# A change to a kernel

A Trainium2 kernel in raw Bass. Each change is traced through the code before it is run; then its result is given, and at the end why.

## The inputs

The reference program's inputs, by name, type and shape:

~~~text
x: float32 [16, 256, 256]
ctx_768: float32 [16, 256, 192]
L0_xattn_ln1_g: float32 [256]
L0_xattn_ln1_b: float32 [256]
L0_xattn_ln2_g: float32 [256]
L0_xattn_ln2_b: float32 [256]
L0_xattn_ln3_g: float32 [256]
L0_xattn_ln3_b: float32 [256]
L0_xattn_sa_wq: float32 [256, 1024]
L0_xattn_sa_wk: float32 [256, 1024]
L0_xattn_sa_wv: float32 [256, 1024]
L0_xattn_sa_wo: float32 [1024, 256]
L0_xattn_sa_bo: float32 [256]
L0_xattn_ca_wq: float32 [256, 1024]
L0_xattn_ca_wk: float32 [192, 1024]
L0_xattn_ca_wv: float32 [192, 1024]
L0_xattn_ca_wo: float32 [1024, 256]
L0_xattn_ca_bo: float32 [256]
L0_xattn_ff_w1: float32 [256, 2048]
L0_xattn_ff_b1: float32 [2048]
L0_xattn_ff_w2: float32 [1024, 256]
L0_xattn_ff_b2: float32 [256]
~~~

## The kernel

This version passes the check below. Parts that the changes do not touch are left out, as marked.

~~~python
from contextlib import ExitStack
import concourse.bass as bass
from concourse import mybir
F32 = mybir.dt.float32
F32R = mybir.dt.float32r
ACT = mybir.ActivationFunctionType
ALU = mybir.AluOpType
AX = mybir.AxisListType
P = 128
B, S, D = 16, 256, 256
DC = 192
H, DH = 16, 64
DA = H * DH
FF = 4 * D
KD = D // P
TT = S // P
PAIRS = H // 2
SLOTS = B * PAIRS
ATT = 2 * SLOTS
XW = TT * D
SCALE = float(DH) ** -0.5
EPS = 1e-5
CH = 1024
HC = CH // 2
NCH = 6
HALF = PAIRS // 2
HOLD = 8
QTR = 4
QUARTERS = (2, 5, 6, 7)
OWN = (slice(0, 64), slice(64, 128))
OTHER = (slice(64, 128), slice(0, 64))
K1, Q1, K2 = range(3)
COPIES = 4
AHEAD = 3
def sequence(n):
    return n if n < B else (n - HOLD) % B
class Slot:
    def __init__(self, c, count, per=1):
        self.c, self.count, self.per = c, count, per
    def has(self, k):
        return 0 <= k < self.count
    def wait(self, eng, sem, k, unit=1, short=0):
        if k > 0:
            eng.wait_ge(sem, k * unit - short)
    def x_cols(self, n, first=0, cols=XW):
        seq = sequence(n) if self.per == 1 else 2 * n
        start = seq % HOLD * XW + first
        return slice(start, start + cols)
def run_slots(first, last, count, body, per=1):
    for c in range(first, last):
        body(Slot(c, count, per))
def block_kernel(nc, x, ctxt, ln1_g, ln1_b, ln2_g, ln2_b, ln3_g, ln3_b, sa_wq, sa_wk, sa_wv, sa_wo,
                 sa_bo, ca_wq, ca_wk, ca_wv, ca_wo, ca_bo, ff_w1, ff_b1, ff_w2, ff_b2, out):
    ctx = ExitStack()
    with ctx:
        def sb(name, shape, dt=F32):
            return ctx.enter_context(nc.sbuf_tensor(name, shape, dt))
        def pb(name, shape):
            return ctx.enter_context(nc.psum_tensor(name, shape, F32))
        def sem(name):
            return ctx.enter_context(nc.semaphore(name))
        WA = sb("WA", [P, NCH, 2, CH], F32R)
        WB = sb("WB", [P, NCH, 2, CH], F32R)
        WO = sb("WO", [P, PAIRS, 2, D], F32R)
        XR = sb("XR", [P, HOLD * XW])
        QKS = sb("QKS", [P, 2, 4, S], F32R)
        HT = sb("HT", [P, 2, 2, KD, S], F32R)
        CT = sb("CT", [P, 2, 3, S], F32R)
        VR = sb("VR", [P, 2, TT, 2, 256], F32R)
        PT = sb("PT", [P, 2, 2 * TT * S])
        PH = sb("PH", [P, 2, 2 * TT * S], F32R)
        PL = sb("PL", [P, 2 * TT * S], F32R)
        RX = sb("RX", [P, 2, 2, 3, S], F32R)
        XN = sb("XN", [P, XW])
        HF = sb("HF", [P, XW])
        RB = sb("RB", [P, 2, S])
        VF = sb("VF", [P, S])
        ON = sb("ON", [P, 2, S])
        OT = sb("OT", [P, 2, TT * P], F32R)
        STG = sb("STG", [P, CH])
        IDN = sb("IDN", [P, P])
        BOUT = sb("BOUT", [P, D])
        LNG = sb("LNG", [P, 3, 2, KD])
        B1 = sb("B1", [P, 2 * FF // P])
        ST6 = sb("ST6", [P, 4, 6])
        MV = sb("MV", [P, 4, 2])
        VE = sb("VE", [P, 4])
        RSTD = sb("RSTD", [P, 4])
        MHALF = sb("MHALF", [P, 4])
        NM = sb("NM", [P, 4])
        DEN = sb("DEN", [P, 2, 4])
        RDEN = sb("RDEN", [P, 32])
        RDT = sb("RDT", [P, 2, 32])
        QKB = pb("QKB", [P, 512])
        VB = pb("VB", [P, 512])
        S1 = pb("S1", [P, 2, 512])
        PTB = pb("PTB", [P, 2, 512])
        PVB = pb("PVB", [P, 512])
        WOP = pb("WOP", [P, 512])
        DS = nc.dram_tensor("denominators", (4, 32, P), F32, kind="Internal").ap()
        def near(n):
            return (XN if n % 2 else HF)[:, :]
        def far(n):
            return (HF if n % 2 else XN)[:, :]
        HS = nc.dram_tensor("rows", (3, P, XW), F32, kind="Internal").ap()
        def raw(n, half):
            if half:
                return XR[:, (2 + n) * XW:(3 + n) * XW]
            if n < 4:
                return PT[:, n // 2, n % 2 * HC:(n % 2 + 1) * HC]
            return STG[:, 0:HC] if n == 4 else RB[:, :, :].rearrange("p a s -> p (a s)")
# ... lines 112 to 118 left out
        d_cx = sem("d_cx")
        d_hs = sem("d_hs")
        d_hl = sem("d_hl")
        d_fs = sem("d_fs")
        d_fl = sem("d_fl")
        d_dup = [sem(f"d_dup{n}") for n in range(2)]
        d_ds = [sem(f"d_ds{n}") for n in range(4)]
        d_rb = [sem(f"d_rb{n}") for n in range(2)]
# ... lines 127 to 130 left out
        s_pw = sem("s_pw")
# ... lines 132 to 150 left out
                self.act_hf = sem("act_hf")
# ... lines 152 to 160 left out
                self.dve_xn = sem("dve_xn")
                self.dve_th = sem("dve_th")
# ... lines 163 to 178 left out
            def __init__(self, n, W):
                self.n, self.W, self.cross = n, W, n == 1
            def h_passes(self, w, par):
                for k in range(KD):
                    for wp, ap in ((0, 0), (0, 1), (1, 0)):
                        yield self.W[:, w + k, wp, :], HT[:, par, ap, k, :]
            def kv_passes(self, w, par):
                if not self.cross:
                    yield from self.h_passes(w, par)
                    return
                for chunk, wp, tile in ((w, 0, 0), (w, 0, 2), (w, 1, 0), (w + 1, 0, 1), (w + 1, 1, 1)):
                    yield self.W[:, chunk, wp, :], CT[:, par, tile, :]
        attentions = (Attention(0, WA), Attention(1, WB))
        def pe_first_rows(e, k, bank):
            e.wait_ge(a.dve_xn, 1)
            for t in range(TT):
                last = e.transpose(bank[:, S + t * P:S + (t + 1) * P],
                                   XN[:, t * D + k * P:t * D + (k + 1) * P], IDN[:, :])
            last.then_inc(a.pe_h, 1)
        def pe_scores(e, sl):
            c = sl.c
            if sl.has(c):
                e.wait_ge(d_dup[c % 2], 16 * COPIES * (c // 2 + 1))
                sl.wait(e, a.act_exp, 2 * c)
                for i in range(2):
                    for qt in range(TT):
                        q = RX[:, c % 2, i, Q1, qt * P:(qt + 1) * P]
                        o = S1[:, i, qt * S:(qt + 1) * S]
                        e.matmul(o, q, RX[:, c % 2, i, K1, :], start=True, stop=False)
                        last = e.matmul(o, q, RX[:, c % 2, i, K2, :], start=False, stop=True)
                    last.then_inc(a.pe_s, 1)
        def pe_slot(e, sl):
# ... lines 211 to 268 left out
            if sl.has(c - 2):
# ... lines 270 to 283 left out
                last.then_inc(a.pe_pv, 1)
        def v_part(v, part):
            vr = VR[:, v // 2 % 2, v % 2, :, :]
            if part == 0:
                return vr.rearrange("p g (h d) -> p g h d", d=DH)[:, :, 0:4:3, :]
            return vr[:, :, DH:DH + P].rearrange("p g (h d) -> p g h d", d=DH)
        def act_first_rows(e, k, bank):
            e.wait_ge(a.pe_h, k + 1)
            e.activation(HF[:, k * S:(k + 1) * S], bank[:, S:2 * S], ACT.Identity,
                         bias=LNG[:, 0, 1, k:k + 1], scale=LNG[:, 0, 0, k:k + 1]).then_inc(a.act_hf, 1)
        def act_gain_bias(e, n, k):
            e.wait_ge(a.dve_th, n)
            h = near(n)[:, k * S:(k + 1) * S]
            e.activation(h, h, ACT.Identity, bias=LNG[:, n // B, 1, k:k + 1],
                         scale=LNG[:, n // B, 0, k:k + 1]).then_inc(a.act_hf, 1)
        def load_turned(e, dst, src, done, *parts):
            for q in parts:
                e.dma_start(dst[q * 32:(q + 1) * 32, :].rearrange("j (b f) -> j b f", b=4),
                            src[:, q * P:(q + 1) * P].rearrange("(b j) f -> j b f", b=4)).then_inc(done, 16)
        def act_load_rows(e, n, *parts):
            e.wait_ge(d_hs, 16 * n)
            e.wait_ge(a.pl_ht, 2 * n)
            if n >= B:
                e.wait_ge(a.pl_ct, 2 * (n - B + 1))
            load_turned(e, far(n), HS[0, :, :], d_hl, *parts)
        def act_load_ctx(e, n, *pieces):
            e.wait_ge(a.dve_th, n - 1)
            src = ctxt[sequence(n), :, :]
            for piece in pieces:
                k, part = divmod(piece, 4)
                col = k * P + (part - k * 2 * (part // 2)) * 32
                e.dma_start(near(n)[part * 32:(part + 1) * 32, k * S:(k + 1) * S].rearrange("j (g i) -> j g i", i=32),
                            src[:, col:col + 32].rearrange("(g j) i -> j g i", j=32)).then_inc(d_cx, 16)
        def act_slot(e, sl):
# ... lines 318 to 330 left out
                if pair in (3, 4):
                    act_gain_bias(e, seq + 1, pair - 3)
            if pair in (3, 4, 5) and sl.has(PAIRS * (seq + 2)) and seq + 2 >= B:
                act_load_ctx(e, seq + 2, *range(3 * (pair - 3), min(3 * (pair - 2), 8)))
            if sl.has(c):
                sl.wait(e, a.pe_t, c - 1)
                sl.wait(e, a.dve_rc, c - 1)
# ... lines 338 to 348 left out
                    e.wait_ge(d_dup[k % 2], 16 * COPIES * (k // 2))
                e.activation(QKS[:, k % 2, 0:2, :], QKB[:, :].rearrange("p (u s) -> p u s", u=2), ACT.Copy) \
                    .then_inc(a.act_hi, 1)
            if ATT - 3 <= c < ATT - 1:
                act_ffn_h(e, 0, c - ATT + 3)
            if sl.has(c - 1):
                s = c - 1
                sl.wait(e, a.pe_t, s + 1)
                sl.wait(e, a.pe_pv, s - 1)
                e.activation(PH[:, s % 2, :], PTB[:, :, :].rearrange("p i n -> p (i n)"), ACT.Copy) \
                    .then_inc(a.act_ph, 1)
            if prepares and pair == 1:
                act_load_rows(e, seq + 1, 2, 3)
        def dve_stats(e, sl, a, n, *tiles):
            for t in tiles or range(TT * sl.per):
                last = e.bn_stats(ST6[:, t, :], XR[:, sl.x_cols(n, t * D, D)])
                if t == TT * sl.per - 1:
                    last.then_inc(a.dve_st, 1)
        def dve_aggregate(e, sl, a, n):
            sl.wait(e, a.dve_st, n + 1)
            for t in range(TT * sl.per):
                last = e.bn_aggr(MV[:, t, :], ST6[:, t, :])
            last.then_inc(a.dve_mv, 1)
        def dve_normalize(e, sl, a, n, dest=None, tiles=()):
            sl.wait(e, a.pl_rs, n + 1)
            for t in tiles or range(TT * sl.per):
                rows = XR[:, sl.x_cols(n, t * D, D)]
                if dest is None:
                    to = XN[:, t * D:(t + 1) * D]
                else:
                    to = dest[t // TT].rearrange("p (a k t i) -> p t k a i", a=4, k=KD, t=TT)[:, t % TT]
                    rows = rows.rearrange("p (k a i) -> p k a i", a=4, k=KD)
                last = e.tensor_scalar(to, rows, MV[:, t, 0:1], RSTD[:, t:t + 1], ALU.subtract, ALU.mult)
                if t == TT * sl.per - 1:
                    last.then_inc(a.dve_xn, 1)
        def dve_turn_rows(e, n):
            e.wait_ge(d_hl, 64 * n)
            e.transpose(near(n).rearrange("p (g b j) -> p g b j", g=2 * TT, b=4),
                        far(n).rearrange("p (b g i) -> p g b i", b=4, g=2 * TT)).then_inc(a.dve_th, 1)
        def dve_turn_ctx(e, n):
            e.wait_ge(d_cx, 128 * (n - B + 1))
            e.wait_ge(a.pl_ht, 2 * n)
            e.transpose(far(n), near(n)).then_inc(a.dve_tc, 1)
        def dve_await_x(e, sl, n):
            if n < B:
                e.wait_ge(d_x[n % HOLD], 16 * (n // HOLD + 1))
            elif n < B + HOLD:
                sl.wait(e, a.dve_xo, sequence(n) + 1)
            else:
                e.wait_ge(d_x[n % HOLD], 16 * 3)
        def dve_p_low(e, s, i):
            cols = slice(i * TT * S, (i + 1) * TT * S)
            e.tensor_tensor(PL[:, cols], PTB[:, i, :], PH[:, s % 2, cols].bitcast(F32),
                            ALU.subtract).then_inc(a.dve_pl, 1)
        def dve_slot(e, sl):
            c = sl.c
# ... lines 405 to 433 left out
            if sl.has(c + AHEAD):
                k = c + AHEAD
                sl.wait(e, a.act_hi, k + 1)
                e.tensor_tensor(QKS[:, k % 2, 2:4, :], QKB[:, :].rearrange("p (u s) -> p u s", u=2),
                                QKS[:, k % 2, 0:2, :].bitcast(F32), ALU.subtract).then_inc(a.dve_lo, 1)
            if prepares and pair == 2:
                dve_turn_rows(e, seq + 1)
# ... lines 441 to 461 left out
        def pool_rstd(e, sl, a, n):
            tiles = TT * sl.per
            sl.wait(e, a.dve_mv, n + 1)
            e.tensor_scalar(VE[:, 0:tiles], MV[:, 0:tiles, 1], EPS, None, ALU.add).then_inc(a.pl_ve, 1)
            sl.wait(e, a.pl_ve, n + 1)
            e.tensor_tensor(RSTD[:, 0:tiles], VE[:, 0:tiles], MHALF[:, 0:tiles], ALU.pow).then_inc(a.pl_rs, 1)
        def pool_add_bias(e, sl, a, n, *tiles):
            sl.wait(e, a.dve_xn, n + 1)
            for t in tiles or range(TT * sl.per):
                xt = XR[:, sl.x_cols(n, t * D, D)]
                last = e.tensor_tensor(xt, xt, BOUT[:, :], ALU.add)
                if t == TT * sl.per - 1:
                    last.then_inc(a.pl_xb, 1)
        def pool_split_h(e, sl, n, k):
            sl.wait(e, a.act_hf, 2 * n + k + 1)
            if n > 1:
                sl.wait(e, a.pe_v, PAIRS * (n - 1))
                sl.wait(e, a.pe_qk, PAIRS * (n - 1))
            h = near(n)[:, k * S:(k + 1) * S]
            e.tensor_copy(HT[:, n % 2, 0, k, :], h).then_inc(a.pl_hh, 1)
            sl.wait(e, a.pl_hh, 2 * n + k + 1)
            e.tensor_tensor(HT[:, n % 2, 1, k, :], h, HT[:, n % 2, 0, k, :].bitcast(F32),
                            ALU.subtract).then_inc(a.pl_ht, 1)
        def pool_split_ctx(e, sl, n, k):
            m, par = n - B, n % 2
# ... lines 487 to 495 left out
            else:
                low = CT[64:128, par, 1, :]
                e.tensor_tensor(low, f[64:128], low.bitcast(F32), ALU.subtract).then_inc(a.pl_ct, 1)
                e.wait_ge(a.pl_ct, 2 * m + 2)
        def pool_split_wo(e, n, load, p):
            e.wait_ge(d_wst, 32 * load)
            k = PAIRS * n + p
            if n:
                e.wait_ge(a.pe_wo, SLOTS - PAIRS + p + 1)
            raw = STG[:, p % HALF * D:(p % HALF + 1) * D]
            e.tensor_copy(WO[:, p, 0, :], raw).then_inc(s_oh, 1)
            e.wait_ge(s_oh, k + 1)
            e.tensor_tensor(WO[:, p, 1, :], raw, WO[:, p, 0, :].bitcast(F32), ALU.subtract).then_inc(s_ow, 1)
        def pool_split_w(e, W, n, load, quarter, done):
            cols = slice(quarter * CH // QTR, (quarter + 1) * CH // QTR)
            k = QTR * (done + n) + quarter
            e.wait_ge(d_wst, 32 * load)
            if done == 0 and n < KD:
                e.tensor_scalar(STG[:, cols], STG[:, cols], SCALE, None, ALU.mult).then_inc(s_sc, 1)
                e.wait_ge(s_sc, k + 1)
            e.tensor_copy(W[:, n, 0, cols], STG[:, cols]).then_inc(s_ph, 1)
            e.wait_ge(s_ph, k + 1)
            e.tensor_tensor(W[:, n, 1, cols], STG[:, cols], W[:, n, 0, cols].bitcast(F32),
                            ALU.subtract).then_inc(s_pw, 1)
        def pool_weights(e, c):
            seq, pair = divmod(c, PAIRS)
# ... lines 522 to 540 left out
        def pool_slot(e, sl):
            c = sl.c
            seq, pair = divmod(c, PAIRS)
            prepares = c >= 0 and sl.has(PAIRS * (seq + 1))
            if sl.has(c):
                sl.wait(e, a.dve_vf, c + 1)
                sl.wait(e, a.pe_pv, c - c % 2 - 2)
                v = VF[:, :].rearrange("p (g h d) -> p g h d", g=2, d=DH)
                e.tensor_copy(v_part(c, 0), v).then_inc(a.pl_vh, 1)
                sl.wait(e, a.pl_vh, c + 1)
                e.tensor_tensor(v_part(c, 1), v, v_part(c, 0).bitcast(F32), ALU.subtract).then_inc(a.pl_v, 1)
            if pair == 7 and sl.has(PAIRS * (seq + 2)) and seq + 2 >= B:
                pool_split_ctx(e, sl, seq + 2, 0)
            if prepares:
                if pair == 0 and seq + 1 >= B:
                    pool_split_ctx(e, sl, seq + 1, 1)
                if pair in (3, 4):
                    pool_split_h(e, sl, seq + 1, pair - 3)
            pool_weights(e, c)
            if prepares and pair in (5, 6):
                if seq + 1 == B and pair == 5:
                    e.wait_ge(d_bo, 32)
                pool_add_bias(e, sl, a, seq + 1, pair - 5)
            if sl.has(c - 3):
                s = c - 3
                sl.wait(e, a.dve_ad, s + 1)
                e.wait_ge(d_rb[s % 2], 32 * (s // 2 + 1))
                e.tensor_tensor(ON[:, s % 2, :], ON[:, s % 2, :], RB[:, s % 2, :], ALU.mult).then_inc(a.pl_or, 1)
                sl.wait(e, a.pl_or, s + 1)
                sl.wait(e, a.pe_wo, s)
                e.tensor_copy(OT[:, 0, :], ON[:, s % 2, :]).then_inc(a.pl_oh, 1)
                sl.wait(e, a.pl_oh, s + 1)
                e.tensor_tensor(OT[:, 1, :], ON[:, s % 2, :], OT[:, 0, :].bitcast(F32),
                                ALU.subtract).then_inc(a.pl_o, 1)
            if pair == 5 and sl.has(PAIRS * (seq + 2)):
                pool_rstd(e, sl, a, seq + 2)
        NCK = B // 2
        FU = NCK * PAIRS
        CW = 2 * S
        class FfnStages:
            def __init__(self):
# ... lines 582 to 589 left out
                self.dve_mv = sem("dve_mv_f")
                self.dve_xn = sem("dve_xn_f")
                self.dve_th = sem("dve_th_f")
                self.dve_ch = sem("dve_ch_f")
                self.dve_ht = sem("dve_ht_f")
                self.dve_xo = sem("dve_xo_f")
                self.pl_ve = sem("pl_ve_f")
                self.pl_rs = sem("pl_rs_f")
                self.pl_xb = sem("pl_xb_f")
        fs = FfnStages()
        RXF = RX[:, :, :, :, :].rearrange("p r i u s -> p (r i u s)")
        FHT = ((RXF[:, 0:KD * CW], RXF[:, KD * CW:2 * KD * CW]), (PH[:, 0, :], PH[:, 1, :]))
        def rounded(chunk, part, k):
            return FHT[chunk % 2][part][:, k * CW:(k + 1) * CW]
        FH = HT[:, :, :, :, :].rearrange("p r a k s -> p (r a k s)") \
            .rearrange("p (r a s) -> p r a s", r=2, a=2)
        FG = PT[:, 0, :].rearrange("p (r s) -> p r s", r=2)
        FV = PT[:, 1, :].rearrange("p (r s) -> p r s", r=2)
        AG = (S1, PTB)
        OB = (QKB, VB)
        ROWS = (XN[:, :], HF[:, :])
        TURNED = (STG[:, 0:CW], STG[:, CW:2 * CW])
        def w1(k, part, col):
            return WA[:, 2 * k + col // CH, part, col % CH:col % CH + P]
        def w2(f, part):
            return WA[:, 4 + f // 4, part, (f % 4) * D:(f % 4 + 1) * D]
        def pe_ffn(e, sl):
            c = sl.c
            chunk, f = c // PAIRS, c % PAIRS
            if sl.has(c):
                if f == 0:
                    sl.wait(e, fs.dve_ht, KD * (chunk + 1))
                sl.wait(e, fs.dve_hf, c - 1)
                if c == 0:
                    e.wait_ge(s_pw, 2 * QTR * NCH)
                    e.wait_ge(a.act_exp, 2 * ATT)
                if c == 1:
                    e.wait_ge(a.dve_pl, 2 * ATT)
                for g in range(2):
                    n = 0
                    for k in range(KD):
                        for wp, ap in ((0, 0), (0, 1), (1, 0)):
                            last = e.matmul(AG[c % 2][:, g, :], w1(k, wp, g * FF + f * P),
                                            rounded(chunk, ap, k), start=n == 0, stop=n == 5)
                            n += 1
                last.then_inc(fs.pe_f1, 1)
            if sl.has(c - 1):
                s = c - 1
                f = s % PAIRS
                sl.wait(e, fs.dve_hl, s + 1)
                for t in range(2 * TT):
                    if f == 0 and t % 2 == 0:
                        sl.wait(e, fs.dve_xo, s, 1, PAIRS // 2 if t == 0 else 0)
                    for n, (hp, wp) in enumerate(((0, 0), (0, 1), (1, 0))):
                        last = e.matmul(OB[t // 2][:, (t % 2) * D:(t % 2 + 1) * D],
                                        FH[:, s % 2, hp, t * P:(t + 1) * P], w2(f, wp),
                                        start=f == 0 and n == 0 and t % 2 == 0,
                                        stop=f == PAIRS - 1 and n == 2, skip_group_check=True)
                last.then_inc(fs.pe_f2, 1)
        def act_ffn_h(e, chunk, k):
            e.wait_ge(fs.dve_th, 2 * (chunk + 1))
            e.activation(ROWS[k], ROWS[k], ACT.Identity, bias=LNG[:, 2, 1, k:k + 1],
                         scale=LNG[:, 2, 0, k:k + 1]).then_inc(fs.act_hf, 1)
        def act_ffn(e, sl):
            c = sl.c
            if sl.has(c):
                f = c % PAIRS
                sl.wait(e, fs.pe_f1, c + 1)
                sl.wait(e, fs.dve_hf, c - 1)
                if c == 0:
                    e.wait_ge(a.pe_t, ATT)
                e.activation(FG[:, c % 2, :], AG[c % 2][:, 1, :], ACT.Gelu,
                             bias=B1[:, PAIRS + f:PAIRS + f + 1]).then_inc(fs.act_g, 1)
            if c >= 0 and c % PAIRS == 5 and sl.has(c + PAIRS):
                for k in range(KD):
                    act_ffn_h(e, c // PAIRS + 1, k)
        def dve_ffn_turn(e, chunk, h):
            e.wait_ge(d_fl, 128 * (chunk + 1))
            for k in range(KD):
                last = e.transpose(ROWS[k][:, h * S:(h + 1) * S].rearrange("p (t b j) -> p t b j", t=TT, b=4),
                                   TURNED[h].rearrange("p (b k t i) -> p k t b i", b=4, k=KD, t=TT)[:, k])
            last.then_inc(fs.dve_th, 1)
        def dve_ffn_split(e, sl, chunk):
            for k in range(KD):
                sl.wait(e, fs.act_hf, KD * chunk + k + 1)
                if k == 0:
                    sl.wait(e, fs.pe_f1, PAIRS * (chunk - 1))
                e.tensor_copy(rounded(chunk, 0, k), ROWS[k]).then_inc(fs.dve_ch, 1)
                sl.wait(e, fs.dve_ch, KD * chunk + k + 1)
                e.tensor_tensor(rounded(chunk, 1, k), ROWS[k], rounded(chunk, 0, k).bitcast(F32),
                                ALU.subtract).then_inc(fs.dve_ht, 1)
        def dve_ffn(e, sl):
            c = sl.c
            chunk, f = c // PAIRS, c % PAIRS
            if c == 0:
                e.wait_ge(a.pe_t, ATT)
                e.wait_ge(a.pe_v, ATT)
                e.wait_ge(a.pe_qk, ATT)
            if sl.has(c):
                r = c % 2
                sl.wait(e, fs.act_g, c + 1)
                e.scalar_tensor_tensor(FV[:, r, :], AG[r][:, 0, :], B1[:, f:f + 1], FG[:, r, :],
                                       ALU.add, ALU.mult).then_inc(fs.dve_hf, 1)
                sl.wait(e, fs.dve_hf, c + 1)
                sl.wait(e, fs.pe_f2, c - 1)
                e.tensor_copy(FH[:, r, 0, :], FV[:, r, :]).then_inc(fs.dve_hh, 1)
                sl.wait(e, fs.dve_hh, c + 1)
                e.tensor_tensor(FH[:, r, 1, :], FV[:, r, :], FH[:, r, 0, :].bitcast(F32),
                                ALU.subtract).then_inc(fs.dve_hl, 1)
            if f == 0 and c > 0:
                sl.wait(e, fs.pe_f2, c)
                sl.wait(e, fs.pl_xb, chunk)
                for h in range(2):
                    cols = sl.x_cols(chunk - 1, h * XW)
                    e.tensor_tensor(XR[:, cols], OB[h][:, :], XR[:, cols], ALU.add) \
                        .then_inc(fs.dve_xo, PAIRS // 2)
            if sl.has(PAIRS * (chunk + 1)):
                if f == 1:
                    if chunk + 1 >= NCK // 2:
                        for r in (2 * chunk + 2, 2 * chunk + 3):
                            e.wait_ge(d_x[r % HOLD], 16 * 4)
                    dve_stats(e, sl, fs, chunk + 1)
                    dve_aggregate(e, sl, fs, chunk + 1)
                if f == 2:
                    dve_normalize(e, sl, fs, chunk + 1, ROWS)
                if f in (4, 5):
                    dve_ffn_turn(e, chunk + 1, f - 4)
                if f == 6:
                    dve_ffn_split(e, sl, chunk + 1)
        def pe_attention_slot(e, sl):
            pe_scores(e, sl)
            pe_slot(e, sl)
        def act_weights(e, n, half):
            e.wait_ge(d_wA[NCH * half + n], 16)
            e.activation(WA[:, n, 0, half * HC:(half + 1) * HC], raw(n, half), ACT.Copy,
                         scale=SCALE if n < KD else 1.0).then_inc(s_whi, 1)
        def dve_weights(e, n, half):
            cols = slice(half * HC, (half + 1) * HC)
            hi = WA[:, n, 0, cols].bitcast(F32)
            e.wait_ge(s_whi, NCH * half + n + 1)
            if n < KD:
                e.scalar_tensor_tensor(WA[:, n, 1, cols], raw(n, half), SCALE, hi, ALU.mult, ALU.subtract) \
                    .then_inc(s_wlo, 1)
            else:
                e.tensor_tensor(WA[:, n, 1, cols], raw(n, half), hi, ALU.subtract).then_inc(s_wlo, 1)
        def act_attention_slot(e, sl):
            act_slot(e, sl)
            if -2 <= sl.c <= 0:
                act_weights(e, 2 * sl.c + 4, 1)
                act_weights(e, 2 * sl.c + 5, 1)
            if sl.c == PAIRS * 2:
                e.wait_ge(d_sm, 16 * 5)
        def dve_attention_slot(e, sl):
            c = sl.c
            dve_slot(e, sl)
            if -2 <= c <= 0:
                dve_weights(e, 2 * c + 4, 1)
                dve_weights(e, 2 * c + 5, 1)
            if c == ATT - 11:
                e.wait_ge(a.dve_xo, B + HOLD + 2)
                dve_stats(e, zero_ffn, fs, 0, 0, 1)
            if c == ATT - 10:
                dve_stats(e, zero_ffn, fs, 0, 2, 3)
            if c == ATT - 9:
                dve_aggregate(e, zero_ffn, fs, 0)
            if c == ATT - 8:
                e.wait_ge(a.pl_ht, 4 * B)
                e.wait_ge(a.pl_ct, 2 * B)
                dve_normalize(e, zero_ffn, fs, 0, ROWS, (0, 1))
            if c == ATT - 7:
                dve_normalize(e, zero_ffn, fs, 0, ROWS, (2, 3))
            if ATT - 5 <= c < ATT - 3:
                dve_ffn_turn(e, 0, c - ATT + 5)
            if c == ATT - 1:
                dve_ffn_split(e, zero_ffn, 0)
        def pool_attention_slot(e, sl):
            pool_slot(e, sl)
            if sl.c == ATT - 9:
                pool_rstd(e, zero_ffn, fs, 0)
        def ffn(eng, slot, first=0):
            run_slots(first, FU + 1, FU, lambda sl: slot(eng, sl), per=2)
# ... lines 771 to 773 left out
        def _(e):
            xv = x.rearrange("b (t p) d -> p b t d", p=P)
            ov = out.rearrange("b (t p) d -> p b t d", p=P)
            XV = XR[:, :].rearrange("p (b t d) -> p b t d", b=HOLD, t=TT)
            def load_gains(n, *gain_and_bias):
                for m, v in enumerate(gain_and_bias):
                    e.dma_start(LNG[:, n, m, :], v.rearrange("(k p) -> p k", p=P),
                                allow_slow_non_contiguous=True).then_inc(d_g1 if n == 0 else d_sm, 16)
            def load_x(src, b):
                e.dma_start(XV[:, b % HOLD, :, :], src[:, b, :, :]).then_inc(d_x[b % HOLD], 16)
            def save_x(b):
                e.dma_start(ov[:, b, :, :], XV[:, b % HOLD, :, :]).then_inc(d_sv[b % HOLD], 16)
            def load_weights(n, half):
                w, k = (sa_wq, sa_wk, sa_wv)[n // KD], n % KD
                e.dma_start(raw(n, half), w[k * P:(k + 1) * P, half * HC:(half + 1) * HC]) \
                    .then_inc(d_wA[NCH * half + n], 16)
            load_x(xv, 0)
            for n in range(NCH):
# ... lines 792 to 795 left out
            def stage(src, dst=STG[:, :]):
                h = P // 2
                for part, rows in ((slice(0, h), src[0]), (slice(h, P), src[1])):
                    e.dma_start(dst[part], rows).then_inc(d_wst, 16)
            def stage_rows(w):
                v = w.rearrange("(g p) n -> p g n", p=P)
                stage((v[0:P // 2], v[P // 2:P]), STG[:, :].rearrange("p (g n) -> p g n", n=D))
            def store_rows(n):
                e.wait_ge(a.dve_xn, n + 1)
                if n > 1:
                    e.wait_ge(d_hl, 64 * (n - 1))
                e.dma_start(HS[0, :, :], near(n)).then_inc(d_hs, 16)
            def store_ffn_rows(chunk):
                e.wait_ge(fs.dve_xn, chunk + 1)
                if chunk:
                    e.wait_ge(d_fl, 128 * chunk)
                for h in range(2):
                    e.dma_start(HS[1 + h, :, :], ROWS[h]).then_inc(d_fs, 16)
            def load_ffn_rows(chunk):
                e.wait_ge(d_fs, 32 * (chunk + 1))
                if chunk:
                    e.wait_ge(fs.dve_th, 2 * chunk)
                else:
                    e.wait_ge(s_pw, 2 * QTR * NCH)
                for h in range(2):
                    load_turned(e, TURNED[h], HS[1 + h, :, :], d_fl, 0, 1, 2, 3)
            half = DA // 2
            def copy_ring(k):
                r, done = k % 2, d_dup[k % 2]
                e.wait_ge(a.dve_lo, k + 1)
                if k >= 2:
                    e.wait_ge(a.pe_s, 2 * (k - 1))
                for i in range(2):
                    e.dma_start(RX[OWN[i], r, i, :, :].bitcast(F32), QKS[OWN[i], r, 0:3, :].bitcast(F32)) \
                        .then_inc(done, 16)
                    e.dma_start(RX[OTHER[i], r, i, K1:Q1 + 1, :].bitcast(F32), QKS[OWN[i], r, 0:4:3, :].bitcast(F32)) \
                        .then_inc(done, 16)
            def save_den(s):
                e.wait_ge(a.dve_rt, s + 1)
                if s >= 4:
                    e.wait_ge(d_rb[s % 2], 32 * ((s - 4) // 2 + 1))
                e.dma_start(DS[s % 4, :, :].rearrange("j (b r) -> b j r", b=4),
                            RDT[:, s % 2, :]).then_inc(d_ds[s % 4], 16)
            def spread_den(s):
                e.wait_ge(d_ds[s % 4], 16 * (s // 4 + 1))
                if s >= 2:
                    e.wait_ge(a.pl_or, s - 1)
                for i in range(2):
                    e.dma_start(RB[OWN[i], s % 2, :],
                                DS[s % 4, TT * i:TT * (i + 1), :].rearrange("t p -> (t p)").partition_broadcast(P // 2)) \
                        .then_inc(d_rb[s % 2], 16)
            def stage_cross(n):
                w, k = (ca_wq, ca_wk, ca_wv)[n // 2], n % 2
                if n % 2 == 0:
                    stage((w[0:P // 2, :], w[P // 2:P, :]))
                elif n == 1:
                    stage((w[P:P + P // 2, :], w[P + P // 2:2 * P, :]))
                else:
                    stage((w[P:DC, :], w[P:DC, :]))
            def stage_ffn(n):
                if n < 4:
                    w = ff_w1[n // 2 * P:(n // 2 + 1) * P, n % 2 * CH:(n % 2 + 1) * CH]
                    stage((w[0:P // 2, :], w[P // 2:P, :]))
                else:
                    stage_rows(ff_w2[(n - 4) * half:(n - 3) * half, :])
            def spill(c):
                seq, pair = divmod(c, PAIRS)
                n = seq - 1
                if n < 0 or n % B >= HOLD:
                    return
                b = sequence(n)
                if pair == 5:
                    e.wait_ge(a.dve_xo, n + 1)
                    save_x(b)
                if pair == 7:
                    e.wait_ge(d_sv[b % HOLD], 16 * (n // B + 1))
                    load_x(xv if n < B else ov, (b + HOLD) % B)
            def weights(c):
# ... lines 874 to 877 left out
                if c == 0:
                    e.wait_ge(s_wlo, NCH)
                    stage_rows(sa_wo[0:half, :])
                if c == 1:
                    e.dma_start(BOUT[:, :], sa_bo.partition_broadcast(P)).then_inc(d_bo, 16)
                if 2 <= c < HOLD:
                    e.wait_ge(s_wlo, 2 * NCH)
                    load_x(xv, c)
                if c == 3:
# ... lines 887 to 892 left out
                if c == PAIRS + 4:
                    e.dma_start(B1[:, :], ff_b1.rearrange("(k p) -> p k", p=P),
                                allow_slow_non_contiguous=True).then_inc(d_sm, 16)
                if pair == 1 and 1 <= seq <= NCH:
                    if seq == 1:
                        e.wait_ge(s_ow, PAIRS)
                    else:
                        e.wait_ge(s_pw, QTR * (seq - 1))
                    stage_cross(seq - 1)
                if c == PAIRS * (NCH + 1) + 1:
                    e.wait_ge(s_pw, QTR * NCH)
                    stage_rows(ca_wo[0:half, :])
                if c == SLOTS - PAIRS - 1:
                    e.wait_ge(a.pl_xb, B)
                    e.dma_start(BOUT[:, :], ca_bo.partition_broadcast(P)).then_inc(d_bo, 16)
                if c == SLOTS + 1:
                    e.wait_ge(s_ow, PAIRS + HALF)
                    stage_rows(ca_wo[half:, :])
                if pair == 1 and B + 1 <= seq <= B + NCH:
                    if seq == B + 1:
                        e.wait_ge(s_ow, 2 * PAIRS)
                    else:
                        e.wait_ge(s_pw, QTR * (NCH + seq - B - 1))
                    stage_ffn(seq - B - 1)
                if pair == 0 and 0 <= seq < 2 * B - 1:
                    store_rows(seq + 1)
                if c == ATT - 6:
                    store_ffn_rows(0)
                if c == ATT - 5:
                    load_ffn_rows(0)
                if c == ATT - PAIRS:
                    e.wait_ge(a.pl_xb, 2 * B)
                    e.dma_start(BOUT[:, :], ff_b2.partition_broadcast(P)).then_inc(d_bo, 16)
            for c in range(-AHEAD, ATT + 2):
                if c >= 2:
                    spread_den(c - 2)
                if 1 <= c <= ATT:
                    save_den(c - 1)
                if 0 <= c - 1 + AHEAD < ATT and c - 1 >= -AHEAD:
                    copy_ring(c - 1 + AHEAD)
                weights(c)
                spill(c)
            for chunk in range(NCK):
                if chunk + 1 < NCK:
                    store_ffn_rows(chunk + 1)
                    load_ffn_rows(chunk + 1)
                e.wait_ge(fs.dve_xo, PAIRS * (chunk + 1))
                for b in (2 * chunk, 2 * chunk + 1):
                    save_x(b)
# ... lines 942 to 948 left out
        def _(e):
            e.memset(IDN[:, :], 0.0).then_inc(s_id0, 1)
            e.memset(MHALF[:, :], -0.5).then_inc(s_ini, 1)
            e.wait_ge(s_id0, 1)
            e.affine_select(out=IDN[:, :], in_=IDN[:, :], compare_op=ALU.not_equal, fill=1.0, base=0,
                            pattern=[[-1, P]], channel_multiplier=1).then_inc(s_id, 1)
            e.wait_ge(s_ini, 1)
            pool_rstd(e, zero, a, 0)
            pool_split_h(e, zero, 0, 0)
            pool_split_h(e, zero, 0, 1)
            pool_rstd(e, zero, a, 1)
            run_slots(0, ATT + 3, ATT, lambda sl: pool_attention_slot(e, sl))
            e.wait_ge(d_bo, 48)
            pool_add_bias(e, zero_ffn, fs, 0)
            for chunk in range(1, NCK):
                pool_rstd(e, zero_ffn, fs, chunk)
                pool_add_bias(e, zero_ffn, fs, chunk)
        @block.scalar
        def _(e):
            for n in range(KD):
                act_weights(e, n, 0)
            e.wait_ge(d_g1, 16 * 2)
            act_first_rows(e, 0, VB)
            act_first_rows(e, 1, PVB)
            for n in range(KD, NCH):
                act_weights(e, n, 0)
            run_slots(-AHEAD, ATT + 1, ATT, lambda sl: act_attention_slot(e, sl))
            for j in range(2):
                act_slot(e, Slot(ATT + 1 + j, ATT))
                act_ffn(e, Slot(j, FU, 2))
            ffn(e, act_ffn, 2)
        @block.vector
        def _(e):
            for r in range(2):
                for i in range(2):
                    e.memset(RX[OTHER[i], r, i, K2, :].bitcast(F32), 0.0).then_inc(s_ring, 1)
            e.memset(RDEN[:, :], 1.0).then_inc(s_ring, 1)
            dve_await_x(e, zero, 0)
            dve_stats(e, zero, a, 0)
            dve_aggregate(e, zero, a, 0)
            dve_normalize(e, zero, a, 0)
            for n in range(NCH):
                dve_weights(e, n, 0)
            run_slots(-AHEAD, ATT + 1, ATT, lambda sl: dve_attention_slot(e, sl))
            for j in range(3):
                dve_slot(e, Slot(ATT + 1 + j, ATT))
                dve_ffn(e, Slot(j, FU, 2))
            e.wait_ge(a.dve_xo, 2 * B)
            ffn(e, dve_ffn, 3)
        @block.tensor
        def _(e):
            e.wait_ge(s_id, 1)
            pe_first_rows(e, 0, VB)
            pe_first_rows(e, 1, PVB)
            e.wait_ge(s_ring, 4)
            run_slots(-AHEAD, ATT, ATT, lambda sl: pe_attention_slot(e, sl))
            for j in range(4):
                pe_slot(e, Slot(ATT + j, ATT))
                pe_ffn(e, Slot(j, FU, 2))
            ffn(e, pe_ffn, 4)
_INS = ['x', 'ctx_768', 'L0_xattn_ln1_g', 'L0_xattn_ln1_b', 'L0_xattn_ln2_g', 'L0_xattn_ln2_b',
# ... lines 1010 to 1013 left out
def kernel(**inputs):
# ... lines 1015 to 1020 left out
    for name in _INS:
        a = _np.ascontiguousarray(inputs[name])
        arrays[f"in_{name}_dram"] = a
        args.append(nc.dram_tensor(f"in_{name}_dram", a.shape, _mybir.dt.from_np(a.dtype),
                                   kind="ExternalInput").ap())
    args.append(nc.dram_tensor("out_dram", (B, S, D), F32, kind="ExternalOutput").ap())
# ... lines 1027 to 1030 left out
~~~

## The check

Each version is built for the chip and then run in the instruction-level simulator with its race detector on. The run must end, and the outputs must be finite and agree with the reference within bounds. A version can fail by a data race, a semaphore race, a deadlock, NaN or inf, wrong values, a read of memory that it has not written, or a refusal by the build. The simulator fills memory that was never written with NaN and refuses most reads of bytes that still belong to an earlier tile. The race detector takes semaphore waits and drains, with what follows from them, as order. Queue order serves between TensorE's matmuls and transposes, except in the row-tile case below; on another engine it does not order a compute instruction's write after an earlier compute instruction's read, whatever the distance. It also counts as data races, when nothing orders them, two engines on one PSUM bank and 32-partition quadrant, reads included; two matmuls from different row tiles of one tiling mode into one bank and quadrant; and two Pool instructions in which different Q7 cores both read or both write the same 16 partitions, the cores being counted from each operand's start partition. A wait on an engine's compute instruction covers its earlier compute instructions. Most reads of SBUF or PSUM bytes last written under another tensor's name are refused, padding included.

## Change 1, to the kernel above

~~~diff
--- before.py
+++ after.py
@@ -119,8 +119,8 @@
         d_cx = sem("d_cx")
         d_hs = sem("d_hs")
         d_hl = sem("d_hl")
-        d_fs = sem("d_fs")
-        d_fl = sem("d_fl")
+        d_fs = [sem(f"d_fs{n}") for n in range(2)]
+        d_fl = [sem(f"d_fl{n}") for n in range(2)]
         d_dup = [sem(f"d_dup{n}") for n in range(2)]
         d_ds = [sem(f"d_ds{n}") for n in range(4)]
         d_rb = [sem(f"d_rb{n}") for n in range(2)]
@@ -331,7 +331,7 @@
                 if pair in (3, 4):
                     act_gain_bias(e, seq + 1, pair - 3)
             if pair in (3, 4, 5) and sl.has(PAIRS * (seq + 2)) and seq + 2 >= B:
-                act_load_ctx(e, seq + 2, *range(3 * (pair - 3), min(3 * (pair - 2), 8)))
+                act_load_ctx(e, seq + 2, *((0,), (3,), (6, 7))[pair - 3])
             if sl.has(c):
                 sl.wait(e, a.pe_t, c - 1)
                 sl.wait(e, a.dve_rc, c - 1)
@@ -349,8 +349,11 @@
                     e.wait_ge(d_dup[k % 2], 16 * COPIES * (k // 2))
                 e.activation(QKS[:, k % 2, 0:2, :], QKB[:, :].rearrange("p (u s) -> p u s", u=2), ACT.Copy) \
                     .then_inc(a.act_hi, 1)
-            if ATT - 3 <= c < ATT - 1:
-                act_ffn_h(e, 0, c - ATT + 3)
+            if ATT - 8 <= c < ATT - 4:
+                load_ffn_rows(e, 0, 2 * (c - ATT + 8) + 1)
+            if c == ATT - 2:
+                act_ffn_h(e, 0, 0)
+                act_ffn_h(e, 0, 1)
             if sl.has(c - 1):
                 s = c - 1
                 sl.wait(e, a.pe_t, s + 1)
@@ -359,6 +362,8 @@
                     .then_inc(a.act_ph, 1)
             if prepares and pair == 1:
                 act_load_rows(e, seq + 1, 2, 3)
+            if pair in (3, 4) and sl.has(PAIRS * (seq + 2)) and seq + 2 >= B:
+                act_load_ctx(e, seq + 2, *((1, 2), (4, 5))[pair - 3])
         def dve_stats(e, sl, a, n, *tiles):
             for t in tiles or range(TT * sl.per):
                 last = e.bn_stats(ST6[:, t, :], XR[:, sl.x_cols(n, t * D, D)])
@@ -379,7 +384,7 @@
                     to = dest[t // TT].rearrange("p (a k t i) -> p t k a i", a=4, k=KD, t=TT)[:, t % TT]
                     rows = rows.rearrange("p (k a i) -> p k a i", a=4, k=KD)
                 last = e.tensor_scalar(to, rows, MV[:, t, 0:1], RSTD[:, t:t + 1], ALU.subtract, ALU.mult)
-                if t == TT * sl.per - 1:
+                if sl.per == 2 and t % TT == TT - 1 or t == TT * sl.per - 1:
                     last.then_inc(a.dve_xn, 1)
         def dve_turn_rows(e, n):
             e.wait_ge(d_hl, 64 * n)
@@ -466,7 +471,7 @@
             sl.wait(e, a.pl_ve, n + 1)
             e.tensor_tensor(RSTD[:, 0:tiles], VE[:, 0:tiles], MHALF[:, 0:tiles], ALU.pow).then_inc(a.pl_rs, 1)
         def pool_add_bias(e, sl, a, n, *tiles):
-            sl.wait(e, a.dve_xn, n + 1)
+            sl.wait(e, a.dve_xn, (n + 1) * sl.per)
             for t in tiles or range(TT * sl.per):
                 xt = XR[:, sl.x_cols(n, t * D, D)]
                 last = e.tensor_tensor(xt, xt, BOUT[:, :], ALU.add)
@@ -590,8 +595,8 @@
                 self.dve_mv = sem("dve_mv_f")
                 self.dve_xn = sem("dve_xn_f")
                 self.dve_th = sem("dve_th_f")
-                self.dve_ch = sem("dve_ch_f")
-                self.dve_ht = sem("dve_ht_f")
+                self.s_hh = sem("s_hh_f")
+                self.s_ht = sem("s_ht_f")
                 self.dve_xo = sem("dve_xo_f")
                 self.pl_ve = sem("pl_ve_f")
                 self.pl_rs = sem("pl_rs_f")
@@ -618,7 +623,7 @@
             chunk, f = c // PAIRS, c % PAIRS
             if sl.has(c):
                 if f == 0:
-                    sl.wait(e, fs.dve_ht, KD * (chunk + 1))
+                    sl.wait(e, fs.s_ht, KD * (chunk + 1))
                 sl.wait(e, fs.dve_hf, c - 1)
                 if c == 0:
                     e.wait_ge(s_pw, 2 * QTR * NCH)
@@ -646,6 +651,15 @@
                                         start=f == 0 and n == 0 and t % 2 == 0,
                                         stop=f == PAIRS - 1 and n == 2, skip_group_check=True)
                 last.then_inc(fs.pe_f2, 1)
+        def load_ffn_rows(e, chunk, *parts):
+            for part in parts:
+                h, q = divmod(part, 4)
+                e.wait_ge(d_fs[h], 16 * (chunk + 1))
+                if chunk:
+                    e.wait_ge(fs.dve_th, 2 * chunk)
+                else:
+                    e.wait_ge(s_pw, 2 * QTR * NCH)
+                load_turned(e, TURNED[h], HS[1 + h, :, :], d_fl[h], q)
         def act_ffn_h(e, chunk, k):
             e.wait_ge(fs.dve_th, 2 * (chunk + 1))
             e.activation(ROWS[k], ROWS[k], ACT.Identity, bias=LNG[:, 2, 1, k:k + 1],
@@ -660,11 +674,11 @@
                     e.wait_ge(a.pe_t, ATT)
                 e.activation(FG[:, c % 2, :], AG[c % 2][:, 1, :], ACT.Gelu,
                              bias=B1[:, PAIRS + f:PAIRS + f + 1]).then_inc(fs.act_g, 1)
-            if c >= 0 and c % PAIRS == 5 and sl.has(c + PAIRS):
+            if c >= 0 and c % PAIRS == 6 and sl.has(c + PAIRS):
                 for k in range(KD):
                     act_ffn_h(e, c // PAIRS + 1, k)
         def dve_ffn_turn(e, chunk, h):
-            e.wait_ge(d_fl, 128 * (chunk + 1))
+            e.wait_ge(d_fl[h], 64 * (chunk + 1))
             for k in range(KD):
                 last = e.transpose(ROWS[k][:, h * S:(h + 1) * S].rearrange("p (t b j) -> p t b j", t=TT, b=4),
                                    TURNED[h].rearrange("p (b k t i) -> p k t b i", b=4, k=KD, t=TT)[:, k])
@@ -674,10 +688,19 @@
                 sl.wait(e, fs.act_hf, KD * chunk + k + 1)
                 if k == 0:
                     sl.wait(e, fs.pe_f1, PAIRS * (chunk - 1))
-                e.tensor_copy(rounded(chunk, 0, k), ROWS[k]).then_inc(fs.dve_ch, 1)
-                sl.wait(e, fs.dve_ch, KD * chunk + k + 1)
+                e.tensor_copy(rounded(chunk, 0, k), ROWS[k]).then_inc(fs.s_hh, 1)
+                sl.wait(e, fs.s_hh, KD * chunk + k + 1)
                 e.tensor_tensor(rounded(chunk, 1, k), ROWS[k], rounded(chunk, 0, k).bitcast(F32),
-                                ALU.subtract).then_inc(fs.dve_ht, 1)
+                                ALU.subtract).then_inc(fs.s_ht, 1)
+        def pool_ffn_split(e, chunk):
+            for k in range(KD):
+                e.wait_ge(fs.act_hf, KD * chunk + k + 1)
+                if k == 0 and chunk > 1:
+                    e.wait_ge(fs.pe_f1, PAIRS * (chunk - 1))
+                e.tensor_copy(rounded(chunk, 0, k), ROWS[k]).then_inc(fs.s_hh, 1)
+                e.wait_ge(fs.s_hh, KD * chunk + k + 1)
+                e.tensor_tensor(rounded(chunk, 1, k), ROWS[k], rounded(chunk, 0, k).bitcast(F32),
+                                ALU.subtract).then_inc(fs.s_ht, 1)
         def dve_ffn(e, sl):
             c = sl.c
             chunk, f = c // PAIRS, c % PAIRS
@@ -711,11 +734,10 @@
                     dve_stats(e, sl, fs, chunk + 1)
                     dve_aggregate(e, sl, fs, chunk + 1)
                 if f == 2:
+                    sl.wait(e, fs.s_ht, KD * (chunk + 1))
                     dve_normalize(e, sl, fs, chunk + 1, ROWS)
                 if f in (4, 5):
                     dve_ffn_turn(e, chunk + 1, f - 4)
-                if f == 6:
-                    dve_ffn_split(e, sl, chunk + 1)
         def pe_attention_slot(e, sl):
             pe_scores(e, sl)
             pe_slot(e, sl)
@@ -745,26 +767,26 @@
             if -2 <= c <= 0:
                 dve_weights(e, 2 * c + 4, 1)
                 dve_weights(e, 2 * c + 5, 1)
-            if c == ATT - 11:
+            if c == ATT - 16:
                 e.wait_ge(a.dve_xo, B + HOLD + 2)
                 dve_stats(e, zero_ffn, fs, 0, 0, 1)
-            if c == ATT - 10:
+            if c == ATT - 15:
                 dve_stats(e, zero_ffn, fs, 0, 2, 3)
-            if c == ATT - 9:
+            if c == ATT - 14:
                 dve_aggregate(e, zero_ffn, fs, 0)
-            if c == ATT - 8:
+            if c == ATT - 11:
                 e.wait_ge(a.pl_ht, 4 * B)
                 e.wait_ge(a.pl_ct, 2 * B)
                 dve_normalize(e, zero_ffn, fs, 0, ROWS, (0, 1))
-            if c == ATT - 7:
+            if c == ATT - 10:
                 dve_normalize(e, zero_ffn, fs, 0, ROWS, (2, 3))
-            if ATT - 5 <= c < ATT - 3:
-                dve_ffn_turn(e, 0, c - ATT + 5)
+            if ATT - 4 <= c < ATT - 2:
+                dve_ffn_turn(e, 0, c - ATT + 4)
             if c == ATT - 1:
                 dve_ffn_split(e, zero_ffn, 0)
         def pool_attention_slot(e, sl):
             pool_slot(e, sl)
-            if sl.c == ATT - 9:
+            if sl.c == ATT - 13:
                 pool_rstd(e, zero_ffn, fs, 0)
         def ffn(eng, slot, first=0):
             run_slots(first, FU + 1, FU, lambda sl: slot(eng, sl), per=2)
@@ -805,20 +827,12 @@
                 if n > 1:
                     e.wait_ge(d_hl, 64 * (n - 1))
                 e.dma_start(HS[0, :, :], near(n)).then_inc(d_hs, 16)
-            def store_ffn_rows(chunk):
-                e.wait_ge(fs.dve_xn, chunk + 1)
-                if chunk:
-                    e.wait_ge(d_fl, 128 * chunk)
-                for h in range(2):
-                    e.dma_start(HS[1 + h, :, :], ROWS[h]).then_inc(d_fs, 16)
-            def load_ffn_rows(chunk):
-                e.wait_ge(d_fs, 32 * (chunk + 1))
-                if chunk:
-                    e.wait_ge(fs.dve_th, 2 * chunk)
-                else:
-                    e.wait_ge(s_pw, 2 * QTR * NCH)
-                for h in range(2):
-                    load_turned(e, TURNED[h], HS[1 + h, :, :], d_fl, 0, 1, 2, 3)
+            def store_ffn_rows(chunk, *hs):
+                for h in hs:
+                    e.wait_ge(fs.dve_xn, 2 * chunk + h + 1)
+                    if chunk:
+                        e.wait_ge(d_fl[h], 64 * chunk)
+                    e.dma_start(HS[1 + h, :, :], ROWS[h]).then_inc(d_fs[h], 16)
             half = DA // 2
             def copy_ring(k):
                 r, done = k % 2, d_dup[k % 2]
@@ -893,7 +907,7 @@
                 if c == PAIRS + 4:
                     e.dma_start(B1[:, :], ff_b1.rearrange("(k p) -> p k", p=P),
                                 allow_slow_non_contiguous=True).then_inc(d_sm, 16)
-                if pair == 1 and 1 <= seq <= NCH:
+                if pair == 0 and 1 <= seq <= NCH:
                     if seq == 1:
                         e.wait_ge(s_ow, PAIRS)
                     else:
@@ -908,24 +922,24 @@
                 if c == SLOTS + 1:
                     e.wait_ge(s_ow, PAIRS + HALF)
                     stage_rows(ca_wo[half:, :])
-                if pair == 1 and B + 1 <= seq <= B + NCH:
+                if pair == 0 and B + 1 <= seq <= B + NCH:
                     if seq == B + 1:
                         e.wait_ge(s_ow, 2 * PAIRS)
                     else:
                         e.wait_ge(s_pw, QTR * (NCH + seq - B - 1))
                     stage_ffn(seq - B - 1)
-                if pair == 0 and 0 <= seq < 2 * B - 1:
-                    store_rows(seq + 1)
-                if c == ATT - 6:
-                    store_ffn_rows(0)
-                if c == ATT - 5:
-                    load_ffn_rows(0)
                 if c == ATT - PAIRS:
                     e.wait_ge(a.pl_xb, 2 * B)
                     e.dma_start(BOUT[:, :], ff_b2.partition_broadcast(P)).then_inc(d_bo, 16)
             for c in range(-AHEAD, ATT + 2):
                 if c >= 2:
                     spread_den(c - 2)
+                if c % PAIRS == 0 and 0 <= c < ATT - PAIRS:
+                    store_rows(c // PAIRS + 1)
+                if c in (ATT - 10, ATT - 9):
+                    store_ffn_rows(0, c - ATT + 10)
+                if ATT - 8 <= c < ATT - 4:
+                    load_ffn_rows(e, 0, 2 * (c - ATT + 8))
                 if 1 <= c <= ATT:
                     save_den(c - 1)
                 if 0 <= c - 1 + AHEAD < ATT and c - 1 >= -AHEAD:
@@ -934,8 +948,8 @@
                 spill(c)
             for chunk in range(NCK):
                 if chunk + 1 < NCK:
-                    store_ffn_rows(chunk + 1)
-                    load_ffn_rows(chunk + 1)
+                    store_ffn_rows(chunk + 1, 0, 1)
+                    load_ffn_rows(e, chunk + 1, *range(8))
                 e.wait_ge(fs.dve_xo, PAIRS * (chunk + 1))
                 for b in (2 * chunk, 2 * chunk + 1):
                     save_x(b)
@@ -962,6 +976,7 @@
             pool_add_bias(e, zero_ffn, fs, 0)
             for chunk in range(1, NCK):
                 pool_rstd(e, zero_ffn, fs, chunk)
+                pool_ffn_split(e, chunk)
                 pool_add_bias(e, zero_ffn, fs, chunk)
         @block.scalar
         def _(e):
~~~

### Trace

1. Hunks in order.
- `d_fs` and `d_fl` become pairs, one per half.
- ctx pieces are issued as (0), (1,2), (3), (4,5), (6,7).
- ACT issues odd parts of the chunk 0 FFN load at slots ATT-8..ATT-5, and both `act_ffn_h` calls are now at ATT-2.
- FFN `dve_xn` counts 2 per chunk, and `pool_add_bias` waits `(n + 1) * sl.per`.
- `dve_ch`/`dve_ht` become `s_hh`/`s_ht`. Chunk 0 is split by DVE, later chunks by Pool into PH or RX.
- ACT's later `act_ffn_h` moves to f 6, and the DVE turn waits `d_fl[h]` at 64 per chunk.
- Chunk 0 stats, aggregate, rstd and normalize come earlier, the turns one slot later.
- SP: `store_ffn_rows` goes by half, staging moves to pair 0, and `store_rows` moves ahead of `save_den`.

2. Do the ctx pieces still total 8? 1+2+1+2+2 = 8, so 128 per sequence on `d_cx`, matching `128 * (n - B + 1)`. Each call waits `a.dve_th` at n-1. Closed.

3. FFN `dve_xn`: with per 2 the condition holds at t=1 and t=3. Chunk 0's tiles (0,1) give 1 and (2,3) give 2; chunk 1 gives 3 and 4. The store of half h waits `2 * chunk + h + 1`, and `dest[t // TT]` puts tiles 0,1 in ROWS[0] and 2,3 in ROWS[1]. The bias add of chunk 1 waits 4. With per 1 the count is as before. Closed.

4. Are ST6, MV and RSTD free for the earlier stats? The last attention rstd is n=31, Pool slot 237. ATT-16 is slot 240. The stats overwrite ST6 after DVE's normalize waited `pl_rs`, which follows `dve_mv`, if that normalize precedes them; its call is in left-out `dve_slot`. The aggregate at 242 overwrites MV: `dve_turn_rows(31)` in that slot's `dve_slot` comes first and waits `d_hl`, which follows `d_hs` and SP's wait on `dve_xn` at 32. The normalize reads of MV and RSTD are therefore finished. Pool's rstd at 243 waits `dve_mv`. The XR rows are guarded by `dve_xo` at 26. Closed on the printed lines.

5. Normalize at 245 and 246 writes XN and HF. It waits `pl_ht` 64 (Pool slots 243, 244) and `pl_ct` 32. The h split of n=31 follows gain/bias, the turn and its loads. No earlier reader remains, and Pool slot 244 does not need DVE slot 245's normalize. SP stores at 246 and 247 wait on DVE slots 245 and 246. No cycle appears.

6. SP's moved waits: at c=8 staging waits `s_ow` 8, then at c=16 `s_pw` 4, whose last quarter is pair 7 of the sequence before. SP has by then issued `spread_den(c-2)` and `copy_ring(c+2)`, enough for Pool slot c-1. The `pool_weights` lines are left out, so their exact slots cannot be confirmed. `store_rows` at c stands ahead of `save_den(c-1)`; the normalize slot is left out too. No printed cycle.

7. Chunk 0 load: SP takes parts 0,2,4,6 and ACT 1,3,5,7. Each half collects 4 × 16 = 64, the awaited `64 * (chunk + 1)`. Parts 4 and 5 wait `d_fs[1]` at slot 250. STG is free by `s_pw` 48. Closed.

8. Split counts: DVE brings `s_ht` to 2 at ATT-1. Could Pool's increments mix with DVE's? Pool's chunk 1 waits `act_hf` 3. That needs `dve_th`, then the load and the normalize of chunk 1, which came after DVE's wait `s_ht` 2. So Pool brings 3 and 4 strictly later. For `s_hh`, DVE's 2 are likewise first. Normalize of chunk 2 waits 4, so Pool has finished reading ROWS. Closed.

9. Pool writing PH for chunk 1: the last attention readers are the PV matmuls and DVE's low parts. `act_hf` 3 follows ACT's slot 6, which waited `pe_f1` 7, after all PV; DVE's turns follow its low parts. Chunk 2 writes RX and waits `pe_f1` 8. Pool order rstd(1), split(1), bias(1) feeds `pl_xb` 2, wanted at c=16; ACT's slot 6 does not need c=16. No cycle.

10. The turn now waits on half a load. Does half a load say enough about ROWS? `dve_ffn_turn(e, chunk, h)` loops over k and writes `ROWS[k][:, h * S:(h + 1) * S]`, so the h=0 turn writes columns 0:256 of both ROWS[0] and ROWS[1]. Its wait is `d_fl[0]`. Of the two stores' semaphores, those four loads wait only `d_fs[0]`, the end of the store that read ROWS[0]. The store of ROWS[1] increments `d_fs[1]`.

11. Chunk 0: does anything else order it? ACT waits `d_fs[1]` in slot ATT-6 for part 5. DVE's slot ATT-4 waits `a.act_hi` for k = 255 before the turn, an ACT increment from after slot ATT-6. So the ROWS[1] store is known finished. Closed for chunk 0.

12. Chunk 1: SP issues `store_ffn_rows(1, 0, 1)`, then `load_ffn_rows(e, 1, *range(8))`. Parts 0..3 wait `d_fs[0]` at 32; only parts 4..7 wait `d_fs[1]` at 32. DVE's slot 4 turn waits `d_fl[0]` at 128. The other waits DVE passes from FFN slot 2 to slot 4 are `act_g`, `dve_hf`, `pe_f2`, `dve_hh`, `pl_rs`, `s_ht` 2 and `dve_xo` 2·B. None follows `d_fs[1]`: ACT no longer issues or waits on these transfers, and Pool and PE do not look at `d_fs`. The turn may write ROWS[1][:, 0:256] while the store to HS[2] reads it.

13. Does the SP queue order help? The ROWS[1] store is issued before the half 0 loads. The Trainium skill's DMA page says a later descriptor's completion shows an earlier one on the same queue of the same engine has finished reading, but that nothing orders DMAs across the 16 engines, and that the completion semaphore is the ordering a kernel has. The loads have 32 partitions and the store 128; both may spread over all 16 engines, so silicon could often come out right. The check, however, counts semaphore waits, and no wait on `d_fs[1]` lies on this path. The removed 128-count wait required all eight loads, and those waited for both stores. The pair of accesses is unordered in chunks 1..7.

14. Other reuse: TURNED is rewritten after `dve_th` 2·chunk, and HS[1+h] after `d_fl[h]` 64·chunk. Both hold. The first fault forecast is the data race between the SP store reading ROWS[1] and DVE's half 0 turn of chunk 1. The remaining doubt is whether same-queue DMA order is credited for the finished read.

Verdict before the run: it fails with a data race (chance of passing: 22 in 100).

### Result

The version passed the check. It also gave the right result on a Trainium2 chip.

## Why change 1 passed

A near version failed with a semaphore race:

~~~text
SemaphoreRace: SP (I-3518) waits for semaphore $135 d_fs >= 16, which can be met by SP (I-3488) (incremented it to 16) and also by SP (I-3503) (incremented it to 32): on hardware the wait may pass after either.
~~~

From that version to this one:

~~~diff
--- before.py
+++ after.py
@@ -120,6 +120,6 @@
         d_hs = sem("d_hs")
         d_hl = sem("d_hl")
-        d_fs = sem("d_fs")
-        d_fl = sem("d_fl")
+        d_fs = [sem(f"d_fs{n}") for n in range(2)]
+        d_fl = [sem(f"d_fl{n}") for n in range(2)]
         d_dup = [sem(f"d_dup{n}") for n in range(2)]
         d_ds = [sem(f"d_ds{n}") for n in range(4)]
@@ -655,10 +655,10 @@
             for part in parts:
                 h, q = divmod(part, 4)
-                e.wait_ge(d_fs, 32 * chunk + 16 * (h + 1))
+                e.wait_ge(d_fs[h], 16 * (chunk + 1))
                 if chunk:
                     e.wait_ge(fs.dve_th, 2 * chunk)
                 else:
                     e.wait_ge(s_pw, 2 * QTR * NCH)
-                load_turned(e, TURNED[h], HS[1 + h, :, :], d_fl, q)
+                load_turned(e, TURNED[h], HS[1 + h, :, :], d_fl[h], q)
         def act_ffn_h(e, chunk, k):
             e.wait_ge(fs.dve_th, 2 * (chunk + 1))
@@ -679,5 +679,5 @@
                     act_ffn_h(e, c // PAIRS + 1, k)
         def dve_ffn_turn(e, chunk, h):
-            e.wait_ge(d_fl, 128 * chunk + 64 * (h + 1))
+            e.wait_ge(d_fl[h], 64 * (chunk + 1))
             for k in range(KD):
                 last = e.transpose(ROWS[k][:, h * S:(h + 1) * S].rearrange("p (t b j) -> p t b j", t=TT, b=4),
@@ -832,6 +832,6 @@
                     e.wait_ge(fs.dve_xn, 2 * chunk + h + 1)
                     if chunk:
-                        e.wait_ge(d_fl, 128 * chunk)
-                    e.dma_start(HS[1 + h, :, :], ROWS[h]).then_inc(d_fs, 16)
+                        e.wait_ge(d_fl[h], 64 * chunk)
+                    e.dma_start(HS[1 + h, :, :], ROWS[h]).then_inc(d_fs[h], 16)
             half = DA // 2
             def copy_ring(k):
~~~

The near version kept both halves' stores on one `d_fs`. Its loader awaited `32 * chunk + 16 * (h + 1)`, and the message says `d_fs >= 16` can be met by I-3488 or I-3503, likely the two stores of chunk 0. The rule comes from the message. The Trainium skill's DMA page agrees: DMAs in flight on one semaphore can fill each other's count. Half 0 could then be loaded from `HS[1]` before its rows landed.

Here each half has its own semaphore. The loader waits `d_fs[h]` at `16 * (chunk + 1)`, and the next store of that half first waits `d_fl[h]` at `64 * chunk`, whose four loads had each waited for the previous store. No second increment can therefore meet the wait. `d_fl` was split in the same way.

The tightest remaining place is the half 0 turn of chunks 1 to 7. It writes `ROWS[1][:, 0:256]` after waiting only `d_fl[0]`. SP issued the store reading `ROWS[1]` before those loads, on the same queue. The store's slowest dimension is 128 and each load's is 32, so by the DMA page both use k = 16. A later descriptor's completion shows the earlier ones on that engine and queue have finished reading, so the full count covers the store's reads. That the checker credits this order is likely; no message shows it.

The trace in hindsight. Step 13 went wrong. It stated the deciding rule, then wrote that the transfers "may spread over all 16 engines" without working out k, and assumed that "The check, however, counts semaphore waits" excludes what a DMA's completion implies. The shapes were printed: `ROWS[h]` has 128 partitions, and `dst[q * 32:(q + 1) * 32, :]` with source `j b f` has 32 outermost. 16 divides both, so each engine that reads for the store also completes part of every later load. Only a finished read is needed, because the turn overwrites what the store reads; by the page, a later descriptor's completion alone does not show that an earlier one has finished writing.

Step 12 listed the waits correctly, but its step from "None follows `d_fs[1]`" to an unordered pair was false, and step 14 carried that into the verdict. Step 11's order for chunk 0 holds.

The hazard the near run shows, one count filled by two stores, was never tested as a question. Step 1 only noted that the semaphores "become pairs", and steps 7 and 14 checked totals and reuse.

To carry over. When a wait covering several DMAs is narrowed to some of them, give independently awaited stores that can be in flight together separate semaphores. For a buffer an earlier same-queue DMA only reads, compute k for both transfers before calling the overwrite unordered.
